# A change to a kernel

A Trainium2 kernel in Tile for eight cores. Each change is traced through the code before it is run; then its result is given, and at the end why.

## The inputs

From the reference program:

~~~python
kernel_name = 'mk_conv_seq_d2_conv_nchw1024_r2_ce673d'
~~~

The reference program's inputs, by name, type and shape, before any split over the cores:

~~~text
x: bfloat16 [32, 512, 14, 14]
L0_conv_w1: bfloat16 [128, 512, 1, 1]
L0_conv_b1: bfloat16 [128]
L0_conv_g1: bfloat16 [128]
L0_conv_be1: bfloat16 [128]
L0_conv_w2: bfloat16 [128, 128, 3, 3]
L0_conv_b2: bfloat16 [128]
L0_conv_g2: bfloat16 [128]
L0_conv_be2: bfloat16 [128]
L0_conv_w3: bfloat16 [512, 128, 1, 1]
L0_conv_b3: bfloat16 [512]
L0_conv_g3: bfloat16 [512]
L0_conv_be3: bfloat16 [512]
L0_conv_residual_scale: bfloat16 [1]
L1_conv_w1: bfloat16 [128, 512, 1, 1]
L1_conv_w2: bfloat16 [128, 128, 3, 3]
L1_conv_w3: bfloat16 [512, 128, 1, 1]
L1_conv_bias1b: bfloat16 [1]
L1_conv_bias2a: bfloat16 [1]
L1_conv_bias2b: bfloat16 [1]
L1_conv_bias3a: bfloat16 [1]
L1_conv_bias3b: bfloat16 [1]
L1_conv_rscale: bfloat16 [1]
L1_conv_rbias: bfloat16 [1]
~~~

## The kernel

This version passes the check below. Lines that stand in the diff are not repeated here, as marked.

~~~python
from contextlib import ExitStack
import numpy as np
import concourse.bass as bass
import concourse.tile as tile
from concourse import mybir
from concourse.libnrt import (
    PhysicalAddress,
    get_dma_mask_from_physical,
    logical_to_physical_core_id,
)
BF = mybir.dt.bfloat16
F32 = mybir.dt.float32
ACTF = mybir.ActivationFunctionType
ALU = mybir.AluOpType
AX = mybir.AxisListType
ET = mybir.EngineType
N_CORES = 8
IMGS = 4
HW = 196
NJ = 4
NPIX = 32 * HW
EPS = 1e-5
def input_shard_spec():
    return {"x": (("core_a", "core_b", "hbm"), None, None, None)}
def kernel(tc, ins, outs):
    nc = tc.nc
# ... lines 27 to 33 stand in the diff
            const[r, 128] = 1.0 / NPIX
            const[r, 129] = -1.0 / NPIX
# ... lines 36 to 75 stand in the diff
            )
        SC = [
            "L0_conv_residual_scale",
            "L1_conv_bias1b",
            "L1_conv_bias2a",
            "L1_conv_bias2b",
            "L1_conv_bias3a",
            "L1_conv_bias3b",
            "L1_conv_rscale",
            "L1_conv_rbias",
# ... lines 86 to 347 stand in the diff
                return phys, PhysicalAddress.from_phys(phys, node_id=arm.node_id_4)
            for arm in tc.SwitchCoreId([ET.Pool]):
                me = arm.logical % N_CORES
                p0, pa0 = rank_pa(arm, 0)
                if me == 0:
                    tot = sum(
                        get_dma_mask_from_physical(rank_pa(arm, r)[0], p0).bit_count()
                        for r in range(1, N_CORES)
# ... lines 356 to 362 stand in the diff
                    for n in range(IMGS):
# ... lines 364 to 370 stand in the diff
                        )
            pid = nc.sync.partition_id()
            with tc.If(pid == 0):
                for n in range(IMGS):
                    nc.sync.dma_start(
                        out=out[n].rearrange("(p j) h w -> p (j h w)", p=128),
                        in_=os_[n][:].rearrange("p j f -> p (j f)"),
                    )
                for n in range(IMGS):
                    for r in range(1, N_CORES):
                        nc.sync.dma_start(
                            out=out[4 * r + n].rearrange("(p j) h w -> p (j h w)", p=128),
                            in_=slots[:, 7 * n + r - 1, :],
                        )
~~~

## The check

Each version is built for the chip and then run in the instruction-level simulator with its race detector on. The run must end, and the outputs must be finite and agree with the reference within bounds. A version can fail by a data race, a semaphore race, a deadlock, NaN or inf, wrong values, a read of memory that it has not written, or a refusal by the build. The simulator fills memory that was never written with NaN and refuses most reads of bytes that still belong to an earlier tile. Tile gives a tile its slot at its first write; tiles of one tag take their slots in the order in which the code first writes them, while other ready work may be reordered; a deadlock over slots is found when the kernel is built. The race detector takes semaphore waits and drains, with what follows from them, as order. Queue order serves between TensorE's matmuls and transposes, except in the row-tile case below; on another engine it does not order a compute instruction's write after an earlier compute instruction's read, whatever the distance. It also counts as data races, when nothing orders them, two engines on one PSUM bank and 32-partition quadrant, reads included; two matmuls from different row tiles of one tiling mode into one bank and quadrant; and two Pool instructions in which different Q7 cores both read or both write the same 16 partitions, the cores being counted from each operand's start partition. A wait on an engine's compute instruction covers its earlier compute instructions. Most reads of SBUF or PSUM bytes last written under another tensor's name are refused, padding included.

## Change 1, to the kernel above

~~~diff
--- before.py
+++ after.py
@@ -27,7 +27,7 @@
     out = outs[0]
     x = ins["x"]
     GROUPS = [list(range(N_CORES))]
-    const = np.zeros((128, 132), np.float32)
+    const = np.zeros((128, 136), np.float32)
     const[:, :128] = np.eye(128)
     for r in range(16):
         if r % 2 == 0:
@@ -36,40 +36,68 @@
         else:
             const[r, 130] = 1.0 / NPIX
     const[16, 130] = 1.0
+    for r in range(32):
+        const[r, 131] = 1.0 / NPIX
+        const[r, 132 + r % 4] = 1.0 / NPIX
+    const[32, 132:136] = 1.0
     const_dram = nc.inline_tensor(const)
     with ExitStack() as ctx:
         sb = ctx.enter_context(tc.sbuf_pool(name="sb", bufs=1))
         ps = ctx.enter_context(tc.psum_pool(name="ps", bufs=1))
-        def acc(name):
-            return ps.tile([128, 512], F32, tag="acc", bufs=6, name=name)
-        xs = [sb.tile([128, NJ * HW], BF, name=f"x{n}") for n in range(IMGS)]
+        def bank(i, name, shape=(128, 512), dt=F32):
+            return ps.tile(list(shape), dt, tag=f"b{i}", bufs=1, name=name)
+        xs = [sb.tile([128, NJ, HW], BF, name=f"x{n}") for n in range(IMGS)]
         w1n = [sb.tile([128, 512], BF, name=f"w1n{l}") for l in range(2)]
         w2n = [sb.tile([128, 1152], BF, name=f"w2n{l}") for l in range(2)]
         w3n = [sb.tile([128, 512], BF, name=f"w3n{l}") for l in range(2)]
-        cst = sb.tile([128, 132], F32, name="cst")
+        cst = sb.tile([128, 136], F32, name="cst")
         identb = sb.tile([128, 128], BF, name="identb")
         gb = sb.tile([128, 12], BF, name="gb")
         gf = sb.tile([128, 12], F32, name="gf")
         scal = sb.tile([1, 8], BF, name="scal")
         ones = sb.tile([1, 128], BF, name="ones")
-        expo = sb.tile([128, 4], F32, name="expo")
-        recv = [
-            sb.tile([17, w], F32, name=f"recv{k}") for k, w in enumerate((128, 128, 512))
-        ]
+        junk = sb.tile([128, 512], BF, name="junk")
+        junkv = sb.tile([128, 512], BF, name="junkv")
+        recv = [sb.tile([17, 128], F32, name=f"recv{k}") for k in range(2)]
+        recvm = sb.tile([32, 128], F32, name="recvm")
+        recvq = sb.tile([33, 128], F32, name="recvq")
         slots = sb.tile([128, 28, NJ * HW], BF, name="slots")
         def col(name):
             return ins[name].rearrange("(p o) -> p o", o=1)
-        nc.sync.dma_start(out=w1n[0][:], in_=ins["L0_conv_w1"].rearrange("o i h w -> o (i h w)"))
-        for n in range(IMGS):
-            eng = nc.scalar if n < 2 else nc.sync
-            eng.dma_start(out=xs[n][:], in_=x[n].rearrange("(p j) h w -> p (j h w)", p=128))
+        def load_x(eng, n):
+            eng.dma_start(
+                out=xs[n][:].rearrange("p j f -> p (j f)"),
+                in_=x[n].rearrange("(p j) h w -> p (j h w)", p=128),
+            )
+        def load_w(eng, l, which):
+            if which == 3:
+                eng.dma_start(
+                    out=w3n[l][:],
+                    in_=ins[f"L{l}_conv_w3"].rearrange("(p j) i h w -> p (j i h w)", j=NJ),
+                )
+            else:
+                t = (w1n if which == 1 else w2n)[l]
+                eng.dma_start(
+                    out=t[:], in_=ins[f"L{l}_conv_w{which}"].rearrange("o i h w -> o (i h w)")
+                )
+        for t in recv:
+            nc.vector.memset(t[:], EPS)
+        nc.vector.memset(recvq[:], EPS)
+        nc.gpsimd.memset(identb[:], 1.0)
+        nc.gpsimd.affine_select(
+            out=identb[:], in_=identb[:], compare_op=ALU.is_equal, fill=0.0, base=0,
+            pattern=[[-1, 128]], channel_multiplier=1,
+        )
+        load_w(nc.sync, 0, 1)
+        load_x(nc.scalar, 0)
+        load_x(nc.sync, 1)
+        load_x(nc.scalar, 2)
+        load_x(nc.sync, 3)
         nc.gpsimd.dma_start(out=cst[:], in_=const_dram[:, :])
-        nc.sync.dma_start(out=w2n[0][:], in_=ins["L0_conv_w2"].rearrange("o i h w -> o (i h w)"))
+        load_w(nc.sync, 0, 2)
+        load_w(nc.sync, 0, 3)
         for c, nm in enumerate(["L0_conv_g1", "L0_conv_be1", "L0_conv_g2", "L0_conv_be2"]):
             nc.sync.dma_start(out=gb[:, c : c + 1], in_=col(nm))
-        nc.sync.dma_start(
-            out=w3n[0][:], in_=ins["L0_conv_w3"].rearrange("(p j) i h w -> p (j i h w)", j=NJ)
-        )
         for c, nm in enumerate(["L0_conv_g3", "L0_conv_be3"]):
             nc.sync.dma_start(
                 out=gb[:, 4 + 4 * c : 8 + 4 * c], in_=ins[nm].rearrange("(p j) -> p j", j=NJ)
@@ -86,262 +114,403 @@
         ]
         for c, nm in enumerate(SC):
             nc.sync.dma_start(out=scal[:, c : c + 1], in_=col(nm))
-        nc.sync.dma_start(out=w1n[1][:], in_=ins["L1_conv_w1"].rearrange("o i h w -> o (i h w)"))
-        nc.sync.dma_start(out=w2n[1][:], in_=ins["L1_conv_w2"].rearrange("o i h w -> o (i h w)"))
-        nc.sync.dma_start(
-            out=w3n[1][:], in_=ins["L1_conv_w3"].rearrange("(p j) i h w -> p (j i h w)", j=NJ)
-        )
-        for k in range(3):
-            nc.vector.memset(recv[k][:], EPS)
-        nc.vector.memset(ones[:], 1.0)
-        nc.vector.memset(expo[:], -0.5)
-        nc.vector.tensor_copy(identb[:], cst[:, :128])
         a1p = [sb.tile([128, 16, 16], BF, name=f"a1p{n}") for n in range(IMGS)]
         c1p = [sb.tile([128, 16, 16], BF, name=f"c1p{n}") for n in range(IMGS)]
-        for t in a1p + c1p:
-            nc.gpsimd.memset(t[:], 0.0)
         w1t = [sb.tile([128, NJ, 128], BF, name=f"w1t{l}") for l in range(2)]
         w2t = [sb.tile([128, 9, 128], BF, name=f"w2t{l}") for l in range(2)]
         w3t = [sb.tile([128, NJ, 128], BF, name=f"w3t{l}") for l in range(2)]
-        def transposes(dst, views, eng):
-            nb = len(views)
-            pt = ps.tile([128, 8, 128], BF, tag="tr", bufs=1, name=f"tr{nc.next_id()}")
-            for i, v in enumerate(views):
-                nc.tensor.transpose(pt[:, i, :], v, identb[:])
-            if eng == "v":
-                nc.vector.tensor_copy(dst, pt[:, :nb, :])
-            else:
-                nc.scalar.copy(dst, pt[:, :nb, :])
-        def w1_views(l):
-            v = w1n[l][:].rearrange("o (p j) -> o j p", j=NJ)
-            return [v[:, j, :] for j in range(NJ)]
-        def w2_views(l):
-            v = w2n[l][:].rearrange("o (i t) -> o t i", t=9)
-            return [v[:, t, :] for t in range(9)]
-        def w3_views(l):
-            v = w3n[l][:].rearrange("p (j i) -> p j i", j=NJ)
-            return [v[:, j, :] for j in range(NJ)]
-        def prep_w(l, which):
-            if which == 1:
-                transposes(w1t[l][:], w1_views(l), "v")
-            elif which == 2:
-                vs = w2_views(l)
-                transposes(w2t[l][:, 0:5, :], vs[:5], "a")
-                transposes(w2t[l][:, 5:9, :], vs[5:], "v")
-            else:
-                transposes(w3t[l][:], w3_views(l), "a")
-        junk = sb.tile([128, 512], BF, name="junk")
-        junkv = sb.tile([128, 512], BF, name="junkv")
+        sc = sb.tile([128, 8], F32, name="sc")
+        sp = sb.tile([128, 2], F32, name="sp")
+        g3 = sb.tile([128, 8], F32, name="g3")
+        lb = sb.tile([128, 4], F32, name="lb")
+        qa = sb.tile([128, 4], F32, name="qa")
+        qb = sb.tile([128, 4], F32, name="qb")
+        tiny = sb.tile([128, 2], F32, name="tiny")
+        w1v = [w1n[l][:].rearrange("o (p j) -> o j p", j=NJ) for l in range(2)]
+        w2v = [w2n[l][:].rearrange("o (i t) -> o t i", t=9) for l in range(2)]
+        w3v = [w3n[l][:].rearrange("p (j i) -> p j i", j=NJ) for l in range(2)]
         with tc.collective(
             replica_groups=GROUPS,
-            shared_outs=[recv[0][0:16, :], recv[1][0:16, :], recv[2][0:16, :], slots[:]],
-            sems=3 + IMGS,
-        ) as cc:
-            def bn_params(k, rows, nb, gcol, bcol, scale, bias):
-                rsb = sb.tile([2, 128 * nb], F32, name=f"rsb{k}")
-                nc.vector.tensor_copy(rsb[:], rows[0:2, : 128 * nb])
+            shared_outs=[
+                recv[0][0:16, :], recv[1][0:16, :], recvm[:], recvq[0:32, :], slots[:],
+            ],
+            sems=4 + IMGS,
+        ) as cc, tc.manual_schedule(engines={ET.PE, ET.Activation, ET.DVE}):
+            nc.vector.memset(junk[:], 0.0)
+            nc.vector.memset(ones[:], 1.0)
+            nc.vector.memset(qb[:], 0.0)
+            nc.vector.memset(tiny[:], 1.0)
+            for t in a1p + c1p:
+                nc.gpsimd.memset(t[:], 0.0)
+            nc.scalar.activation(tiny[:, 1:2], tiny[:, 0:1], ACTF.Exp)
+            def warm(p, k):
+                for _ in range(k):
+                    nc.tensor.matmul(
+                        p[:, :], lhsT=junk[:, :128], rhs=junk[:], start=True, stop=True
+                    )
+            def transp(b, views, dst, engs):
+                pt = bank(b, f"tr{nc.next_id()}", (128, 8, 128), BF)
+                for i, v in enumerate(views):
+                    nc.tensor.transpose(pt[:, i, :], v, identb[:])
+                nb = len(views)
+                if engs == "v":
+                    nc.vector.tensor_copy(dst, pt[:, :nb, :])
+                else:
+                    nc.scalar.copy(dst, pt[:, :nb, :])
+            def exchange(k, rows_ps, rsb, dst, np_):
+                nc.vector.tensor_copy(rsb[:], rows_ps)
                 inc = cc.remote_dma_broadcast_einops(
-                    recv[k][0:16, :], rsb[:], remote_sem=cc.sems[k], repeat="R p c -> S (R p) c"
-                )
+                    dst, rsb[:], remote_sem=cc.sems[k], repeat="R p c -> S (R p) c"
+                )
+                return inc
+            def bn_params(k, inc, gcol, bcol, red):
                 cc.wait_inc(cc.sems[k], inc, acquire=[recv[k][0:16, :]])
-                red = ps.tile([128, nb, 3], F32, tag="ar", bufs=1, name=f"red{k}")
-                for j in range(nb):
-                    nc.tensor.matmul(
-                        red[:, j, :],
-                        lhsT=recv[k][:, j * 128 : (j + 1) * 128],
-                        rhs=cst[0:17, 128:131],
-                        start=True,
-                        stop=True,
-                    )
-                st = sb.tile([128, nb, 3], F32, name=f"st{k}")
-                nc.vector.tensor_copy(st[:], red[:])
-                m, nm, q = st[:, :, 0], st[:, :, 1], st[:, :, 2]
-                v = sb.tile([128, nb], F32, name=f"v{k}")
-                rstd = sb.tile([128, nb], F32, name=f"rstd{k}")
-                nc.vector.tensor_tensor(out=v[:], in0=m, in1=nm, op=ALU.mult)
-                nc.vector.tensor_tensor(out=v[:], in0=v[:], in1=q, op=ALU.add)
-                nc.gpsimd.tensor_tensor(out=rstd[:], in0=v[:], in1=expo[:, 0:nb], op=ALU.pow)
-                nc.vector.tensor_tensor(out=scale[:], in0=rstd[:], in1=gcol, op=ALU.mult)
-                nc.vector.tensor_tensor(out=bias[:], in0=scale[:], in1=nm, op=ALU.mult)
-                nc.vector.tensor_tensor(out=bias[:], in0=bias[:], in1=bcol, op=ALU.add)
-            prep_w(0, 1)
-            y1 = []
+                nc.tensor.matmul(
+                    red[:, 0:3], lhsT=recv[k][:], rhs=cst[0:17, 128:131], start=True, stop=True
+                )
+                pr = sb.tile([128, 8], F32, name=f"pr{k}")
+                v, nmg, r, s, b, l = (pr[:, i : i + 1] for i in range(6))
+                nc.vector.tensor_scalar(
+                    out=v, in0=red[:, 0:1], scalar1=red[:, 1:2], scalar2=red[:, 2:3],
+                    op0=ALU.mult, op1=ALU.add,
+                )
+                nc.vector.tensor_tensor(out=nmg, in0=red[:, 1:2], in1=gcol, op=ALU.mult)
+                nc.scalar.activation(l, v, ACTF.Ln)
+                nc.scalar.activation(r, l, ACTF.Exp, scale=-0.5)
+                nc.vector.tensor_tensor(out=s, in0=r, in1=gcol, op=ALU.mult)
+                nc.vector.tensor_scalar(
+                    out=b, in0=r, scalar1=nmg, scalar2=bcol, op0=ALU.mult, op1=ALU.add
+                )
+                return s, b
+            def sq_sum(p, st, n):
+                nc.vector.reduce_sum(out=st[:, 0, n : n + 1], in_=p[:, :HW], axis=AX.X)
+                nc.scalar.activation(
+                    junkv[:, :HW], p[:, :HW], ACTF.Square, accum_out=st[:, 1, n : n + 1]
+                )
+            def rows_of(rows, st):
+                for n in range(IMGS):
+                    nc.tensor.matmul(
+                        rows[0:2, :128], lhsT=st[:, :, n], rhs=cst[:, :128],
+                        start=n == 0, stop=n == IMGS - 1,
+                    )
+            y1 = [bank(n, f"y1_{n}") for n in range(IMGS)]
+            warm(y1[3], 4)
+            transp(6, [w1v[0][:, j, :] for j in (0, 1)], w1t[0][:, 0:2, :], "v")
+            transp(5, [w1v[0][:, j, :] for j in (2, 3)], w1t[0][:, 2:4, :], "a")
             st1 = sb.tile([128, 2, IMGS], F32, name="st1")
+            rows1 = bank(7, "rows1")
             for n in range(IMGS):
-                p = acc(f"y1_{n}")
-                y1.append(p)
                 for j in range(NJ):
                     nc.tensor.matmul(
-                        p[:, :HW],
-                        lhsT=w1t[0][:, j, :],
-                        rhs=xs[n][:, j * HW : (j + 1) * HW],
-                        start=j == 0,
-                        stop=j == NJ - 1,
-                    )
-                nc.vector.reduce_sum(out=st1[:, 0, n:n+1], in_=p[:, :HW], axis=AX.X)
-                nc.scalar.activation(
-                    junk[:, :HW], p[:, :HW], ACTF.Square, accum_out=st1[:, 1, n:n+1]
-                )
-            rows = ps.tile([2, 512], F32, tag="ar", bufs=1, name="rows1")
+                        y1[n][:, :HW], lhsT=w1t[0][:, j, :], rhs=xs[n][:, j, :],
+                        start=j == 0, stop=j == NJ - 1,
+                    )
+                if n < IMGS - 1:
+                    warm(y1[3], 1)
+                sq_sum(y1[n], st1, n)
+            tr = bank(6, "trw2a", (128, 8, 128), BF)
+            tr2 = bank(5, "trw2b", (128, 8, 128), BF)
+            for t in range(5):
+                nc.tensor.transpose(tr[:, t, :], w2v[0][:, t, :], identb[:])
+            rows_of(rows1, st1)
+            rsb1 = sb.tile([2, 128], F32, name="rsb1")
+            inc = exchange(0, rows1[0:2, :128], rsb1, recv[0][0:16, :], 2)
+            for t in range(5, 9):
+                nc.tensor.transpose(tr2[:, t - 5, :], w2v[0][:, t, :], identb[:])
+            nc.scalar.copy(w2t[0][:, 0:5, :], tr[:, 0:5, :])
+            nc.vector.tensor_copy(w2t[0][:, 5:9, :], tr2[:, 0:4, :])
+            tr3 = bank(4, "trw3", (128, 8, 128), BF)
+            for j in range(NJ):
+                nc.tensor.transpose(tr3[:, j, :], w3v[0][:, j, :], identb[:])
+            nc.vector.tensor_copy(gf[:], gb[:])
+            nc.scalar.copy(w3t[0][:], tr3[:, 0:4, :])
+            wb = bank(6, "warm1")
+            warm(wb, 5)
+            red1 = bank(7, "red1")
+            s1, b1 = bn_params(0, inc, gf[:, 0:1], gf[:, 1:2], red1)
+            for w in (1, 2, 3):
+                t = {1: w1n, 2: w2n, 3: w3n}[w][1]
+                nc.gpsimd.tensor_copy(t[0:1, 0:1], b1[0:1, :])
+                load_w(nc.sync, 1, w)
+            def norm_relu(eng, dst, src, s, b, tmp, accum=None):
+                if eng == "a":
+                    nc.scalar.activation(dst, src, ACTF.Relu, bias=b, scale=s, accum_out=accum)
+                else:
+                    nc.vector.tensor_scalar(
+                        out=tmp, in0=src, scalar1=s, scalar2=b, op0=ALU.mult, op1=ALU.add
+                    )
+            def img(ap):
+                return ap.rearrange("p (h w) -> p h w", h=14)
             for n in range(IMGS):
-                nc.tensor.matmul(
-                    rows[:, :128], lhsT=st1[:, :, n], rhs=cst[:, :128],
-                    start=n == 0, stop=n == IMGS - 1,
-                )
-            nc.vector.tensor_copy(gf[:], gb[:])
-            s1 = sb.tile([128, 1], F32, name="s1")
-            b1 = sb.tile([128, 1], F32, name="b1")
-            bn_params(0, rows, 1, gf[:, 0:1], gf[:, 1:2], s1, b1)
-            prep_w(0, 2)
-            y2 = []
-            st2 = sb.tile([128, IMGS, 2], F32, name="st2")
+                src = y1[n][:, :HW]
+                if n % 2 == 0:
+                    nc.scalar.activation(
+                        a1p[n][:, 1:15, 1:15], img(src), ACTF.Relu, bias=b1, scale=s1
+                    )
+                else:
+                    tmp = sb.tile([128, HW], F32, name=f"t1_{n}")
+                    nc.vector.tensor_scalar(
+                        out=tmp[:], in0=src, scalar1=s1, scalar2=b1, op0=ALU.mult, op1=ALU.add
+                    )
+                    nc.vector.tensor_scalar(
+                        out=a1p[n][:, 1:15, 1:15], in0=img(tmp[:]), scalar1=0.0, scalar2=None,
+                        op0=ALU.max,
+                    )
+            st2 = sb.tile([128, 2, IMGS], F32, name="st2")
+            y2 = [bank(b, f"y2_{n}") for n, b in enumerate((4, 5, 0, 1))]
+            rows2 = bank(7, "rows2")
             for n in range(IMGS):
-                nc.scalar.activation(
-                    a1p[n][:, 1:15, 1:15],
-                    y1[n][:, :HW].rearrange("p (h w) -> p h w", h=14),
-                    ACTF.Relu, bias=b1[:], scale=s1[:],
-                )
-            for n in range(IMGS):
-                p = acc(f"y2_{n}")
-                y2.append(p)
                 for t in range(9):
                     dy, dx = divmod(t, 3)
                     nc.tensor.matmul(
-                        p[:, :HW],
-                        lhsT=w2t[0][:, t, :],
+                        y2[n][:, :HW], lhsT=w2t[0][:, t, :],
                         rhs=a1p[n][:, dy : dy + 14, dx : dx + 14],
-                        start=t == 0,
-                        stop=t == 8,
-                    )
-                nc.vector.reduce_sum(out=st2[:, n, 0:1], in_=p[:, :HW], axis=AX.X)
-                nc.scalar.activation(
-                    junk[:, :HW], p[:, :HW], ACTF.Square, accum_out=st2[:, n, 1:2]
-                )
-            rows = ps.tile([2, 512], F32, tag="ar", bufs=1, name="rows2")
-            for n in range(IMGS):
-                nc.tensor.matmul(
-                    rows[:, :128], lhsT=st2[:, n, :], rhs=cst[:, :128],
-                    start=n == 0, stop=n == IMGS - 1,
-                )
-            s2 = sb.tile([128, 1], F32, name="s2")
-            b2 = sb.tile([128, 1], F32, name="b2")
-            bn_params(1, rows, 1, gf[:, 2:3], gf[:, 3:4], s2, b2)
-            prep_w(0, 3)
-            prep_w(1, 1)
-            a2 = sb.tile([128, IMGS, HW], BF, name="a2")
-            for n in range(IMGS):
-                nc.scalar.activation(a2[:, n, :], y2[n][:, :HW], ACTF.Relu, bias=b2[:], scale=s2[:])
-            st3 = sb.tile([128, NJ, 2, 2], F32, name="st3")
-            for c in range(2):
-                for j in range(NJ):
-                    p = acc(f"y3_{c}_{j}")
-                    nc.tensor.matmul(
-                        p[:, : 2 * HW], lhsT=w3t[0][:, j, :], rhs=a2[:, 2 * c : 2 * c + 2, :],
-                        start=True, stop=True,
-                    )
-                    nc.vector.reduce_sum(out=st3[:, j, c, 0:1], in_=p[:, : 2 * HW], axis=AX.X)
-                    nc.scalar.activation(
-                        junk[:, : 2 * HW], p[:, : 2 * HW], ACTF.Square,
-                        accum_out=st3[:, j, c, 1:2],
-                    )
-            rows = ps.tile([2, 512], F32, tag="ar", bufs=1, name="rows3")
+                        start=t == 0, stop=t == 8,
+                    )
+                sq_sum(y2[n], st2, n)
+                if n == 1:
+                    scp = bank(6, "scp", (128, 8))
+                    nc.tensor.matmul(scp[:], lhsT=ones[:], rhs=scal[:], start=True, stop=True)
+                    nc.vector.tensor_copy(sc[:], scp[:])
+            tr = bank(6, "trw1", (128, 8, 128), BF)
             for j in range(NJ):
-                for c in range(2):
-                    nc.tensor.matmul(
-                        rows[:, j * 128 : (j + 1) * 128], lhsT=st3[:, j, c, :], rhs=cst[:, :128],
-                        start=c == 0, stop=c == 1,
-                    )
-            scp = ps.tile([128, 8], F32, tag="tr", bufs=1, name="scp")
-            nc.tensor.matmul(scp[:], lhsT=ones[:], rhs=scal[:], start=True, stop=True)
-            sc = sb.tile([128, 8], F32, name="sc")
-            nc.vector.tensor_copy(sc[:], scp[:])
-            sp = sb.tile([128, 2], F32, name="sp")
+                nc.tensor.transpose(tr[:, j, :], w1v[1][:, j, :], identb[:])
+            rows_of(rows2, st2)
+            rsb2 = sb.tile([2, 128], F32, name="rsb2")
+            inc = exchange(1, rows2[0:2, :128], rsb2, recv[1][0:16, :], 2)
+            nc.vector.tensor_copy(w1t[1][:], tr[:, 0:4, :])
+            tr = bank(2, "trw2c", (128, 8, 128), BF)
+            tr2 = bank(3, "trw2d", (128, 8, 128), BF)
+            for t in range(5):
+                nc.tensor.transpose(tr[:, t, :], w2v[1][:, t, :], identb[:])
+            for t in range(5, 9):
+                nc.tensor.transpose(tr2[:, t - 5, :], w2v[1][:, t, :], identb[:])
             nc.scalar.activation(sp[:, 0:1], sc[:, 0:1], ACTF.Abs)
             nc.scalar.activation(sp[:, 0:1], sp[:, 0:1], ACTF.Exp, scale=-1.0)
             nc.scalar.activation(sp[:, 0:1], sp[:, 0:1], ACTF.Ln, bias=1.0)
+            nc.scalar.copy(w2t[1][:, 0:5, :], tr[:, 0:5, :])
+            nc.vector.tensor_copy(w2t[1][:, 5:9, :], tr2[:, 0:4, :])
             nc.vector.tensor_scalar(
                 out=sp[:, 1:2], in0=sc[:, 0:1], scalar1=0.0, scalar2=sp[:, 0:1],
                 op0=ALU.max, op1=ALU.add,
             )
-            g3 = sb.tile([128, 8], F32, name="g3")
             nc.vector.tensor_scalar(
                 out=g3[:], in0=gf[:, 4:12], scalar1=sp[:, 1:2], scalar2=None, op0=ALU.mult
             )
-            lb = sb.tile([128, 3], F32, name="lb")
-            nc.vector.tensor_tensor(out=lb[:, 0:1], in0=sc[:, 1:2], in1=sc[:, 2:3], op=ALU.add)
-            nc.vector.tensor_tensor(out=lb[:, 1:2], in0=sc[:, 3:4], in1=sc[:, 4:5], op=ALU.add)
+            wb = bank(6, "warm2")
+            warm(wb, 5)
+            red2 = bank(7, "red2")
+            s2, b2 = bn_params(1, inc, gf[:, 2:3], gf[:, 3:4], red2)
+            xb = [sb.tile([128, 2, HW], F32, name=f"xb{n}") for n in range(IMGS)]
+            for n in range(IMGS):
+                for j in range(2):
+                    nc.gpsimd.tensor_scalar(
+                        out=xb[n][:, j, :], in0=xs[n][:, j, :], scalar1=g3[:, 4 + j : 5 + j],
+                        scalar2=None, op0=ALU.add,
+                    )
+            a2 = sb.tile([128, IMGS, HW], BF, name="a2")
+            asum = sb.tile([128, IMGS], F32, name="asum")
+            zer = sb.tile([128, HW], BF, name="zer")
+            nc.gpsimd.memset(zer[:], 0.0)
+            def act2(n, eng):
+                src = y2[n][:, :HW]
+                if eng == "a":
+                    nc.scalar.activation(
+                        a2[:, n, :], src, ACTF.Relu, bias=b2, scale=s2,
+                        accum_out=asum[:, n : n + 1],
+                    )
+                else:
+                    tmp = sb.tile([128, HW], F32, name=f"t2_{n}")
+                    nc.vector.tensor_scalar(
+                        out=tmp[:], in0=src, scalar1=s2, scalar2=b2, op0=ALU.mult, op1=ALU.add
+                    )
+                    nc.vector.scalar_tensor_tensor(
+                        out=a2[:, n, :], in0=tmp[:], scalar=0.0, in1=zer[:], op0=ALU.max,
+                        op1=ALU.add, accum_out=asum[:, n : n + 1],
+                    )
+            act2(2, "a")
+            act2(3, "v")
+            act2(0, "a")
+            act2(1, "v")
+            y3b = {(1, 0): 2, (1, 1): 3, (1, 2): 6, (1, 3): 0, (0, 0): 1, (0, 1): 4, (0, 2): 5, (0, 3): 0}
+            bn = sb.tile([128, 2, 4, 3], F32, name="bn")
+            rowm = bank(7, "rowm")
+            rsm = sb.tile([4, 128], F32, name="rsm")
+            for c in (1, 0):
+                for j in (0, 2, 1, 3):
+                    p = bank(y3b[c, j], f"y3_{c}_{j}")
+                    nc.tensor.matmul(
+                        p[:, : 2 * HW], lhsT=w3t[0][:, j, :], rhs=a2[:, 2 * c : 2 * c + 2, :],
+                        start=True, stop=True,
+                    )
+                    if j < 2:
+                        nc.vector.bn_stats(out=bn[:, j, 2 * c : 2 * c + 2, :], in_=p[:, : 2 * HW])
+                    else:
+                        dst = qa if c == 1 else qb
+                        nc.scalar.activation(
+                            junkv[:, : 2 * HW], p[:, : 2 * HW], ACTF.Square,
+                            accum_out=dst[:, j : j + 1],
+                        )
+                if c == 1:
+                    nc.tensor.matmul(
+                        rowm[0:4, :128], lhsT=asum[:], rhs=cst[:, :128], start=True, stop=True
+                    )
+                    incm = exchange(2, rowm[0:4, :128], rsm, recvm[:], 4)
+            nc.vector.scalar_tensor_tensor(
+                out=bn[:, :, :, 0], in0=bn[:, :, :, 1], scalar=float(HW), in1=bn[:, :, :, 1],
+                op0=ALU.mult, op1=ALU.mult,
+            )
+            nc.vector.tensor_reduce(
+                out=qa[:, 0:2], in_=bn[:, :, :, 0::2], axis=AX.XY, op=ALU.add
+            )
+            rowq = bank(7, "rowq")
+            nc.tensor.matmul(rowq[0:4, :128], lhsT=qa[:], rhs=cst[:, :128], start=True, stop=False)
+            nc.tensor.matmul(rowq[0:4, :128], lhsT=qb[:], rhs=cst[:, :128], start=False, stop=True)
+            rsq = sb.tile([4, 128], F32, name="rsq")
+            incq = exchange(3, rowq[0:4, :128], rsq, recvq[0:32, :], 4)
+            cc.wait_inc(cc.sems[2], incm, acquire=[recvm[:]])
+            ma = bank(2, "ma")
+            nc.tensor.matmul(ma[:, 0:1], lhsT=recvm[:], rhs=cst[0:32, 131:132], start=True, stop=True)
+            mf = sb.tile([128, 4], F32, name="mf")
+            mh = sb.tile([128, 3], BF, name="mh")
+            nc.vector.tensor_copy(mf[:, 0:1], ma[:, 0:1])
+            nc.vector.tensor_copy(mh[:, 0:1], mf[:, 0:1])
+            a2c = sb.tile([128, IMGS, HW], BF, name="a2c")
             nc.vector.tensor_scalar(
-                out=lb[:, 2:3], in0=sc[:, 5:6], scalar1=sc[:, 6:7], scalar2=sc[:, 7:8],
-                op0=ALU.mult, op1=ALU.add,
-            )
+                out=a2c[:, 0, :], in0=a2[:, 0, :], scalar1=mf[:, 0:1], scalar2=None, op0=ALU.subtract
+            )
+            nc.vector.tensor_tensor(out=mf[:, 1:2], in0=mf[:, 0:1], in1=mh[:, 0:1], op=ALU.subtract)
+            nc.vector.tensor_copy(mh[:, 1:2], mf[:, 1:2])
+            nc.vector.tensor_tensor(out=mf[:, 2:3], in0=mf[:, 1:2], in1=mh[:, 1:2], op=ALU.subtract)
+            nc.vector.tensor_copy(mh[:, 2:3], mf[:, 2:3])
+            SET = [(0, 3, 6, 7), (1, 4, 5, 2)]
+            y3c = {}
+            def Y(n):
+                for h in range(2):
+                    p = bank(SET[n % 2][h], f"y3c_{n}_{h}")
+                    y3c[n, h] = p
+                    for jj in range(2):
+                        nc.tensor.matmul(
+                            p[:, jj * HW : (jj + 1) * HW], lhsT=w3t[0][:, 2 * h + jj, :],
+                            rhs=a2c[:, n, :], start=True, stop=True,
+                        )
+            Y(0)
+            m3p = bank(2, "m3p")
+            for j in range(NJ):
+                nc.tensor.matmul(
+                    m3p[:, 3 * j : 3 * j + 3], lhsT=w3t[0][:, j, :], rhs=mh[:], start=True, stop=True
+                )
+            nm3 = sb.tile([128, NJ], F32, name="nm3")
+            msq = sb.tile([128, NJ], F32, name="msq")
+            nc.vector.tensor_reduce(
+                out=nm3[:], in_=m3p[:, 0:12].rearrange("p (j k) -> p j k", k=3), axis=AX.X, op=ALU.add
+            )
+            nc.vector.tensor_tensor(out=msq[:], in0=nm3[:], in1=nm3[:], op=ALU.mult)
+            nc.vector.tensor_scalar(
+                out=a2c[:, 1:4, :], in0=a2[:, 1:4, :], scalar1=mf[:, 0:1], scalar2=None,
+                op0=ALU.subtract,
+            )
+            tr = bank(5, "trw3b", (128, 8, 128), BF)
+            for j in range(NJ):
+                nc.tensor.transpose(tr[:, j, :], w3v[1][:, j, :], identb[:])
+            nc.scalar.copy(w3t[1][:], tr[:, 0:4, :])
+            nc.gpsimd.tensor_tensor(out=lb[:, 0:1], in0=sc[:, 1:2], in1=sc[:, 2:3], op=ALU.add)
+            nc.gpsimd.tensor_tensor(out=lb[:, 1:2], in0=sc[:, 3:4], in1=sc[:, 4:5], op=ALU.add)
+            nc.gpsimd.tensor_tensor(out=lb[:, 2:3], in0=sc[:, 5:6], in1=sc[:, 6:7], op=ALU.mult)
+            nc.gpsimd.tensor_tensor(out=lb[:, 2:3], in0=lb[:, 2:3], in1=sc[:, 7:8], op=ALU.add)
+            wb = bank(4, "warm3")
+            warm(wb, 4)
+            cc.wait_inc(cc.sems[3], incq, acquire=[recvq[0:32, :]])
+            red3 = bank(7, "red3")
+            nc.tensor.matmul(
+                red3[:, 0:4], lhsT=recvq[:], rhs=cst[0:33, 132:136], start=True, stop=True
+            )
+            v3 = sb.tile([128, NJ], F32, name="v3")
+            l3 = sb.tile([128, NJ], F32, name="l3")
+            r3 = sb.tile([128, NJ], F32, name="r3")
             s3 = sb.tile([128, NJ], F32, name="s3")
-            b3 = sb.tile([128, NJ], F32, name="b3")
-            bn_params(2, rows, NJ, g3[:, 0:4], g3[:, 4:8], s3, b3)
-            prep_w(1, 2)
-            prep_w(1, 3)
-            os_ = []
-            for n in range(IMGS):
-                x1 = sb.tile([128, NJ, HW], BF, tag="x1r", bufs=2, name=f"x1_{n}")
-                tmp = sb.tile([128, NJ, HW], F32, tag="tmp", bufs=2, name=f"tmp_{n}")
+            nc.vector.tensor_tensor(out=v3[:], in0=red3[:, 0:4], in1=msq[:], op=ALU.subtract)
+            nc.scalar.activation(l3[:], v3[:], ACTF.Ln)
+            nc.scalar.activation(r3[:], l3[:], ACTF.Exp, scale=-0.5)
+            nc.vector.tensor_tensor(out=s3[:], in0=r3[:], in1=g3[:, 0:4], op=ALU.mult)
+            x1 = [sb.tile([128, NJ, HW], BF, name=f"x1_{n}") for n in range(IMGS)]
+            c2 = [sb.tile([128, HW], BF, name=f"c2_{n}") for n in range(IMGS)]
+            os_ = [sb.tile([128, NJ, HW], BF, name=f"o{n}") for n in range(IMGS)]
+            c1b, c2b, c3b = {}, {}, {}
+            def X(n):
+                t01 = sb.tile([128, 2, HW], F32, tag="t01", bufs=2, name=f"t01_{n}")
+                t23 = sb.tile([128, 2, HW], BF, tag="t23", bufs=2, name=f"t23_{n}")
+                u23 = sb.tile([128, 2, HW], BF, tag="u23", bufs=2, name=f"u23_{n}")
+                for jj in range(2):
+                    v = slice(jj * HW, (jj + 1) * HW)
+                    nc.vector.scalar_tensor_tensor(
+                        out=t01[:, jj, :], in0=y3c[n, 0][:, v], scalar=s3[:, jj : jj + 1],
+                        in1=xb[n][:, jj, :], op0=ALU.mult, op1=ALU.add,
+                    )
+                    nc.scalar.activation(
+                        t23[:, jj, :], y3c[n, 1][:, v], ACTF.Identity,
+                        bias=g3[:, 6 + jj : 7 + jj], scale=s3[:, 2 + jj : 3 + jj],
+                    )
+                nc.scalar.activation(x1[n][:, 0:2, :], t01[:], ACTF.Relu)
+                nc.vector.tensor_tensor(out=u23[:], in0=t23[:], in1=xs[n][:, 2:4, :], op=ALU.add)
+                nc.vector.tensor_scalar(
+                    out=x1[n][:, 2:4, :], in0=u23[:], scalar1=0.0, scalar2=None, op0=ALU.max
+                )
+            def C1(n):
+                p = bank(SET[n % 2][0], f"c1_{n}")
+                c1b[n] = p
+                for j in range(NJ):
+                    nc.tensor.matmul(
+                        p[:, :HW], lhsT=w1t[1][:, j, :], rhs=x1[n][:, j, :],
+                        start=j == 0, stop=j == NJ - 1,
+                    )
+            def EV1(n):
+                nc.scalar.activation(
+                    c1p[n][:, 1:15, 1:15], img(c1b[n][:, :HW]), ACTF.Identity, bias=lb[:, 0:1]
+                )
+            def ID(n):
                 for h in range(2):
-                    p = acc(f"z3_{n}_{h}")
-                    for jj in range(2):
-                        j = 2 * h + jj
-                        pv = p[:, jj * HW : (jj + 1) * HW]
-                        nc.tensor.matmul(
-                            pv, lhsT=w3t[0][:, j, :], rhs=a2[:, n, :], start=True, stop=True
-                        )
-                    for jj in range(2):
-                        j = 2 * h + jj
-                        pv = p[:, jj * HW : (jj + 1) * HW]
-                        nc.vector.scalar_tensor_tensor(
-                            out=tmp[:, j, :], in0=pv, scalar=s3[:, j : j + 1],
-                            in1=xs[n][:, j * HW : (j + 1) * HW], op0=ALU.mult, op1=ALU.add,
-                        )
-                        nc.scalar.activation(
-                            x1[:, j, :], tmp[:, j, :], ACTF.Relu, bias=b3[:, j : j + 1]
-                        )
-                p = acc(f"c1_{n}")
-                for j in range(NJ):
-                    nc.tensor.matmul(
-                        p[:, :HW], lhsT=w1t[1][:, j, :], rhs=x1[:, j, :],
-                        start=j == 0, stop=j == NJ - 1,
-                    )
-                nc.scalar.activation(
-                    c1p[n][:, 1:15, 1:15], p[:, :HW].rearrange("p (h w) -> p h w", h=14),
-                    ACTF.Identity, bias=lb[:, 0:1],
-                )
-                p = acc(f"c2_{n}")
+                    p = bank(SET[n % 2][2 + h], f"c3_{n}_{h}")
+                    c3b[n, h] = p
+                    nc.tensor.matmul(
+                        p[:, : 2 * HW], lhsT=identb[:], rhs=x1[n][:, 2 * h : 2 * h + 2, :],
+                        start=True, stop=False,
+                    )
+            def C2(n):
+                p = bank(SET[n % 2][1], f"c2b_{n}")
+                c2b[n] = p
                 for t in range(9):
                     dy, dx = divmod(t, 3)
                     nc.tensor.matmul(
-                        p[:, :HW], lhsT=w2t[1][:, t, :],
-                        rhs=c1p[n][:, dy : dy + 14, dx : dx + 14],
+                        p[:, :HW], lhsT=w2t[1][:, t, :], rhs=c1p[n][:, dy : dy + 14, dx : dx + 14],
                         start=t == 0, stop=t == 8,
                     )
-                c2 = sb.tile([128, HW], BF, tag="c2", bufs=2, name=f"c2s_{n}")
+            def EV2(n):
                 nc.vector.tensor_scalar(
-                    out=c2[:], in0=p[:, :HW], scalar1=lb[:, 1:2], scalar2=None, op0=ALU.add
-                )
-                o = sb.tile([128, NJ, HW], BF, name=f"o{n}")
-                os_.append(o)
-                tmo = sb.tile([128, NJ, HW], F32, tag="tmo", bufs=2, name=f"tmo_{n}")
+                    out=c2[n][:], in0=c2b[n][:, :HW], scalar1=lb[:, 1:2], scalar2=sc[:, 6:7],
+                    op0=ALU.add, op1=ALU.mult,
+                )
+            def C3(n):
                 for h in range(2):
-                    p = acc(f"c3_{n}_{h}")
                     for jj in range(2):
-                        j = 2 * h + jj
                         nc.tensor.matmul(
-                            p[:, jj * HW : (jj + 1) * HW], lhsT=w3t[1][:, j, :], rhs=c2[:],
-                            start=True, stop=True,
+                            c3b[n, h][:, jj * HW : (jj + 1) * HW], lhsT=w3t[1][:, 2 * h + jj, :],
+                            rhs=c2[n][:], start=False, stop=jj == 1,
                         )
-                    sl = slice(2 * h, 2 * h + 2)
-                    nc.vector.scalar_tensor_tensor(
-                        out=tmo[:, sl, :], in0=p[:, : 2 * HW], scalar=sc[:, 6:7],
-                        in1=x1[:, sl, :], op0=ALU.mult, op1=ALU.add,
-                    )
-                    nc.scalar.activation(
-                        o[:, sl, :], tmo[:, sl, :], ACTF.Relu, bias=lb[:, 2:3]
-                    )
+            def OUT(n):
+                nc.scalar.activation(
+                    os_[n][:, 0:2, :], c3b[n, 0][:, : 2 * HW].rearrange("p (j f) -> p j f", j=2),
+                    ACTF.Relu, bias=lb[:, 2:3],
+                )
+                nc.vector.tensor_scalar(
+                    out=os_[n][:, 2:4, :],
+                    in0=c3b[n, 1][:, : 2 * HW].rearrange("p (j f) -> p j f", j=2),
+                    scalar1=lb[:, 2:3], scalar2=0.0, op0=ALU.add, op1=ALU.max,
+                )
+            X(0); C1(0); Y(1); ID(0); EV1(0); X(1); C2(0); C1(1); ID(1); EV2(0); C3(0); OUT(0)
+            EV1(1); Y(2); C2(1); X(2); EV2(1); C1(2); ID(2); C3(1); OUT(1)
+            EV1(2); Y(3); C2(2); X(3); EV2(2); C1(3); ID(3); C3(2); OUT(2)
+            EV1(3); C2(3); EV2(3); C3(3); OUT(3)
             def rank_pa(arm, r):
                 base = arm.logical - arm.logical % N_CORES
                 phys = logical_to_physical_core_id(base + r, arm.node_id_4, trn_type="TRN2")
@@ -356,7 +525,7 @@
                     )
                     for n in range(IMGS):
                         cc.wait_inc(
-                            cc.sems[3 + n], tot, acquire=[slots[:, 7 * n : 7 * n + 7, :]]
+                            cc.sems[4 + n], tot, acquire=[slots[:, 7 * n : 7 * n + 7, :]]
                         )
                 else:
                     mask = get_dma_mask_from_physical(arm.pa.phys, p0)
@@ -364,7 +533,7 @@
                         cc.remote_dma(
                             slots[:, 7 * n + me - 1, :],
                             os_[n][:].rearrange("p j f -> p (j f)"),
-                            remote_sem=cc.sems[3 + n],
+                            remote_sem=cc.sems[4 + n],
                             pid=pa0.pnc,
                             routing_id=pa0.rid,
                             dma_engine_mask=mask,
~~~

### Trace

1. Hunks in order.
 - Const hunk: `const` grows to 136 columns. Column 131 and columns 132:136 are filled for rows 0..31; row 32 gets 1.0 in 132:136.
 - Tile hunk: PSUM tags become b0..b7, one buffer each. `xs` is 3-D. `recv` shrinks to two tiles; `recvm` [32,128] and `recvq` [33,128] are new. `identb` is made on Pool. Loads are reordered.
 - Body hunk: `tc.manual_schedule` for PE, Activation and DVE; four exchanges on `sems=4 + IMGS`; Ln/Exp instead of Pool pow; the third norm is split into a mean and a square exchange; `a2c`, `xb`, `bn`, `qa`, `qb` are new; residual and scale are folded into PSUM.
 - Tail hunks: `cc.sems[3 + n]` becomes `cc.sems[4 + n]` on wait and send.

2. Constants and receive tiles. `red3` multiplies `recvq[:]` (33 rows) by `cst[0:33,132:136]`. Each core sends four rows, so row 4R+p is block p of core R, and r % 4 selects p. Row 32 holds EPS from `nc.vector.memset(recvq[:], EPS)` with weight 1, so E[y²]+EPS results. `recvm` has no memset, but all 32 rows arrive by `"R p c -> S (R p) c"` with R=8, p=4, and `acquire=[recvm[:]]` precedes the read. `cst` and `const` are both 136 wide. This closes.

3. Semaphores: indices 0, 1, 2, 3 serve the exchanges, 4..7 the images; 4+4=8 matches. Both the wait and the remote DMA were moved, so no semaphore has two uses. The wait on index 2 comes in code after exchange 3, and broadcast 2 needs neither that wait nor exchange 3, so no cycle forms.

4. Space. PSUM: eight tags of one 2 KiB bank make exactly eight; a bf16 [128,8,128] tile is 2048 bytes. SBUF: about 44 KiB for `slots`, and roughly 60 KiB for everything else, far below 208 KiB.

5. Does any bank get a new tile before the old one's last access in the fixed order? First part:
 - b0..b3: y1_0..3. `warm(y1[3], ...)` writes y1_3 early, and its j=0 matmul with start=True replaces it.
 - b6: first transposes, trw2a, warm1, scp, trw1, warm2, y3_1_2. Each copy out stands before the next first write.
 - b5: transposes, trw2b, y2_1, y3_0_2. b4: trw3, y2_0, y3_0_1.
 - b0: y1_0, then y2_2 (y1_0 was read by the Relu before), y3_1_3, y3_0_3 (Square of y3_1_3 comes before). b1: y1_1, y2_3, y3_0_0.
 - b2 and b3: trw2c and trw2d after y1_2 and y1_3 are normalised; then y3_1_0 and y3_1_1.
 - b7: rows1, red1, rows2, red2, rowm, rowq, red3, each read before the next write.
No cycle here.

6. The image pipeline, `SET = [(0, 3, 6, 7), (1, 4, 5, 2)]`. Y(0) takes b0, b3 after y3_0_3 and y3_1_1 were read. m3p takes b2 after `ma` is copied. X(0) reads b0, b3; C1(0) takes b0. Y(1) takes b1 and b4 (warm3 done, nobody reads it). ID(0) takes b6, b7; red3 was read by `v3`. C2(0) takes b3 after X(0). ID(1) takes b5, b2 after the copy of trw3b and the reduce of m3p. Y(2) takes b0, b3: EV1(0) and EV2(0) stand before. ID(2) takes b6, b7 after OUT(0). Y(3) takes b1, b4 after EV1(1) and EV2(1). ID(3) takes b5, b2 after OUT(1). For image 3, C2 takes b4 after X(3). No deadlock over slots.

7. Accumulation bits. ID writes columns 0:392 with start=True, stop=False; C3 adds to 0:196 and 196:392 with start=False. Does anything clear that bank between? The banks of ID are SET[2] and SET[3]; Y, C1 and C2 of either parity use 0, 3, 1, 4, so nothing does. Only jj=1 carries stop=True; the Trainium skill's "PSUM — Partial Sum Buffer" states that the last flag has no observable effect on hardware. In Y and m3p each start=True clears only bits, and every group there is one matmul, so data stay.
 `rowq` uses start=True on qa and start=False on qb over the same columns: correct.

8. Are `qa` and `qb` fully written? c=1 writes qa[:,2:4], c=0 writes qb[:,2:4]; qb[:,0:2] is 0 from the memset; qa[:,0:2] comes from the reduce. `bn_stats` over 392 elements yields two triples of count, mean and squared deviation, 196 elements each if split even/odd. Slot 0 becomes 196·mean², and `0::2` sums slots 0 and 2, which is the sum of squares. The reduce over [2,4,2] on XY gives [128,2]. That relies on the instruction's triple format, on which the Trainium skill does not say; `scalar=float(HW)` fits it.

9. Values. `bn_params`: v = m·(−m)+q+eps; r = exp(−0.5 ln v); b = r·(nm·g)+be, equal to the old bias. Only one tensor input is PSUM; pointer scalars from PSUM do not count against it. `v` is positive by EPS, so Ln is finite.
 Third norm: `mf` is the mean of a2; `mh` holds three bf16 parts, so w3·mh is the mean of y3; v3 = E[y²]+eps−mean². y3c is already centred, so scale s3 plus g3[:,4:8] is right: `xb` adds bias for j 0, 1, the Identity bias for j 2, 3. Rounding of a2c to bf16 is ordinary bf16 noise.
 Output: c2 = (y+lb1)·sc6, then w3 plus identity·x1, then +lb2 and Relu; lb2 = sc5·sc6+sc7. This equals the old algebra.

10. Pool work: `affine_select` on identb keeps p−j=0. `nc.gpsimd.tensor_copy(t[0:1, 0:1], b1[0:1, :])` writes one element of a weight tile which the DMA then overwrites; it only delays the load. Transposes of L1 weights come later on PE than everything b1 needs, so no cycle. Pool reads no PSUM: xb, lb and sc are SBUF. `zer` is written by Pool before `act2` reads it, in tracing order. All operands start at partition 0, so no quadrant mismatch and no Q7 core mismatch.

11. Bank sharing of two engines: in `sq_sum` DVE and ACT read one tile, which Tile serializes. In X, DVE reads y3c[n,0] and ACT y3c[n,1], different banks. `t01`, `t23`, `u23` with two buffers: image 2 reuses image 0's slot after X(0) is traced whole. Borders of a1p and c1p come from Pool memsets before the interior writes. Dtypes of matmul pairs agree (fp32 with fp32, bf16 with bf16), and every accumulator is fp32.

12. Weighing: no fault is certain. Residual risk lies in builder behaviour not visible here (manual order together with the core switch and `tc.If`, the `bn_stats` output shape). The riskiest new access is the reuse of banks 6 and 7 by ID(2), closed by `OUT(0)` standing before it; next is the accumulate in C3, closed by `start=True` in ID on banks nothing else touches meanwhile. The forecast is that the check passes.

Verdict before the run: it passes the check (chance of passing: 82 in 100).

### Result

The version passed the check.

## Why change 1 passed

A near version failed with a data race:

~~~text
concourse.bass_interp.WorkerRaceCondition: Worker process crashed during simulation: 1 (exit code 1), 2 (exit code 1), 3 (exit code 1), 4 (exit code 1), 6 (exit code 1), 7 (exit code 1), 8 (exit code 1)
Worker 1 raised bass_rust.RaceCondition: Multi-core race on recv0_119: prior op issued by core 0, current op issued by core 4 (detected on core 0)
WRITE(recv0_119) without proper synchronization with prior op WRITE(recv0_119) which is core 0 DVE instruction #2, but this WRITE is only synchronized with core 0 DVE instructions through #0.
[cut]
~~~

From that version to this one:

~~~diff
--- before.py
+++ after.py
@@ -81,4 +81,7 @@
                     out=t[:], in_=ins[f"L{l}_conv_w{which}"].rearrange("o i h w -> o (i h w)")
                 )
+        for t in recv:
+            nc.vector.memset(t[:], EPS)
+        nc.vector.memset(recvq[:], EPS)
         nc.gpsimd.memset(identb[:], 1.0)
         nc.gpsimd.affine_select(
@@ -135,7 +138,4 @@
         ) as cc, tc.manual_schedule(engines={ET.PE, ET.Activation, ET.DVE}):
             nc.vector.memset(junk[:], 0.0)
-            for t in recv:
-                nc.vector.memset(t[:], EPS)
-            nc.vector.memset(recvq[:], EPS)
             nc.vector.memset(ones[:], 1.0)
             nc.vector.memset(qb[:], 0.0)
@@ -496,5 +496,5 @@
                         nc.tensor.matmul(
                             c3b[n, h][:, jj * HW : (jj + 1) * HW], lhsT=w3t[1][:, 2 * h + jj, :],
-                            rhs=c2[n][:], start=False, stop=True,
+                            rhs=c2[n][:], start=False, stop=jj == 1,
                         )
             def OUT(n):
~~~

The easiest place to break was the receive tiles. `recv[0]`, `recv[1]` and `recvq` are filled by local DVE memsets with EPS, and other cores then push with `remote_dma_broadcast_einops` over rows 0 to 15 of the first two and rows 0 to 31 of `recvq`. A sender needs nothing from the receiver's DVE before its first push, so in this kernel only entry into `tc.collective` orders the memset of `recv[0]` first.

The passing version keeps both memset lines before `with tc.collective(`. The original kernel did the same with `for k in range(3):`.

The near version put them inside, after `nc.vector.memset(junk[:], 0.0)`. Its message reports a write to `recv0_119` issued by core 4 against core 0 DVE instruction #2, while the push is synchronized only through #0. Instruction #2 is the memset of `recv[0]`, because the message calls it a DVE write of that tile and the code has no other.

The deciding rule is that a peer's write needs an ordering after the local write. That comes from the message; that entry into the collective supplies it is inferred from the two versions. A late memset would erase delivered sums with EPS. `recvm` has no memset, so it has no such pair. The change of `stop=True` touches only the last flag of C3's matmuls, of which the message says nothing.

On a chip. No chip run of this version is shown, and a pass in the simulator leaves that open.

The trace in hindsight. The forecast was right, but the deciding risk was never tested. Step 2 names the memset of `recvq` and closes on row contents, without asking what orders it, or those of `recv[0]` and `recv[1]`, before the peers' pushes. Step 12 ranks bank reuse as riskiest instead.
Step 4 is loose in both figures: for `slots`, 28 × 784 × 2 is 43,904 bytes, 42.9 KiB and not 44, and the other SBUF tiles add up to about 67 KiB and not 60. The conclusion stands.
Step 8 rested on an assumed `bn_stats` layout, and step 12 left manual order with the core switch open; the simulator pass settles both for the checker only.

To carry over. When a change moves or adds a local fill of a buffer that peers push into, check that the fill stands before the point that orders those peers, here entry into `tc.collective`.
